# A change to a kernel

A Trainium2 kernel in raw Bass. Each change is traced through the code before it is run; then its result is given, and at the end why.

## The inputs

From the reference program:

~~~python
kernel_name = 'mk_adj_ffn_d4_adj_r2_9c57df'
~~~

The reference program's inputs, by name, type and shape:

~~~text
x: float32 [16, 512, 128]
adj: float32 [512, 512]
L0_gnn_Wg0: float32 [128, 128]
L0_gnn_bg0: float32 [128]
L0_gnn_Wg1: float32 [128, 128]
L0_gnn_bg1: float32 [128]
L0_gnn_Wih: float32 [4, 512, 128]
L0_gnn_Whh: float32 [4, 512, 128]
L0_gnn_bih: float32 [4, 512]
L0_gnn_bhh: float32 [4, 512]
L0_ffn_router_w1: float32 [128, 64]
L0_ffn_router_b1: float32 [64]
L0_ffn_router_w2: float32 [64, 6]
L0_ffn_router_b2: float32 [6]
L0_ffn_expert_w1: float32 [6, 128, 128]
L0_ffn_expert_b1: float32 [6, 128]
L0_ffn_expert_w2: float32 [6, 128, 128]
L0_ffn_expert_b2: float32 [6, 128]
L0_ffn_expert_w3: float32 [6, 128, 128]
L0_ffn_expert_b3: float32 [6, 128]
L1_gnn_W1: float32 [128, 128]
L1_gnn_b1: float32 [128]
L1_gnn_W2: float32 [128, 128]
L1_gnn_b2: float32 [128]
L1_ffn_W_fx: float32 [128, 512]
L1_ffn_b_fx: float32 [512]
L1_ffn_W_x: float32 [128, 512]
L1_ffn_b_x: float32 [512]
L1_ffn_W_slice: float32 [64, 64]
L1_ffn_b_slice: float32 [64]
L1_ffn_W_q: float32 [64, 64]
L1_ffn_W_k: float32 [64, 64]
L1_ffn_W_v: float32 [64, 64]
L1_ffn_W_out: float32 [512, 128]
L1_ffn_b_out: float32 [128]
L1_ffn_temperature: float32 [1, 8, 1, 1]
L2_gnn_W: float32 [128, 128]
L2_gnn_a: float32 [256, 1]
L2_ffn_router_w: float32 [32, 128]
L2_ffn_router_b: float32 [32]
L2_ffn_W1: float32 [32, 128, 32]
L2_ffn_b1: float32 [32, 32]
L2_ffn_W2: float32 [32, 32, 128]
L2_ffn_b2: float32 [32, 128]
L3_gnn_alpha_train: float32 [512]
L3_gnn_w: float32 [128, 128]
L3_gnn_d: float32 [128]
L3_gnn_fc_in_w: float32 [128, 128]
L3_gnn_fc_in_b: float32 [128]
L3_ffn_sW1: float32 [128, 128]
L3_ffn_sb1: float32 [128]
L3_ffn_sW2: float32 [128, 128]
L3_ffn_sb2: float32 [128]
L3_ffn_sW3: float32 [128, 128]
L3_ffn_sb3: float32 [128]
L3_ffn_eW1: float32 [4, 128, 128]
L3_ffn_eb1: float32 [4, 128]
L3_ffn_eW2: float32 [4, 128, 64]
L3_ffn_eb2: float32 [4, 64]
L3_ffn_eW3: float32 [4, 64, 128]
L3_ffn_eb3: float32 [4, 128]
L3_ffn_gW: float32 [128, 4]
L3_ffn_gb: float32 [4]
~~~

## The kernel

This version passes the check below. Parts that the changes do not touch are left out, as marked.

~~~python
from contextlib import ExitStack
import concourse.bass as bass
from concourse import mybir
F32 = mybir.dt.float32
U32 = mybir.dt.uint32
ALU = mybir.AluOpType
ACT = mybir.ActivationFunctionType
AX = mybir.AxisListType
N = 512
B = 16
D = 128
TILES = B * N // 128
class Shared:
    pass
class Common:
    def __init__(self, nc, ctx):
        self.nc = nc
        self.used = []
        self.psum = ctx.enter_context(nc.psum_tensor("banks", [128, 8, 512], F32))
        self.ident = self.sb(ctx, "ident", [128, 128])
        self.ones = self.sb(ctx, "ones", [128, 128])
    def sb(self, ctx, name, shape, dt=F32):
        return ctx.enter_context(self.nc.sbuf_tensor(name, shape, dt))
    def scope(self, ctx, stage):
        def sb(name, shape, dt=F32):
            return self.sb(ctx, f"{stage}_{name}", shape, dt)
        def sem(name):
            s = ctx.enter_context(self.nc.semaphore(f"{stage}_{name}"))
            self.used.append(s)
            return s
        self.used = []
        return sb, sem
    def block(self, ctx):
        ctx.callback(self.clear, list(self.used))
        return ctx.enter_context(self.nc.Block())
    def clear(self, used):
        if used:
            with self.nc.Block() as block:
                @block.sync
# ... lines 40 to 46 stand in the diff
        last = pe.matmul(out[:, b * 128:(b + 1) * 128], col[:, b:b + 1].broadcast_to([128, 128]), ident[:, :],
                         start=True, stop=True)
    return last
def rsqrt_step(v, y, x, tmp):
    v.tensor_tensor(tmp, y, y, ALU.mult)
    v.drain()
    v.tensor_tensor(tmp, tmp, x, ALU.mult)
    v.drain()
    v.tensor_scalar(tmp, tmp, -0.5, 1.5, ALU.mult, ALU.add)
    v.drain()
    v.tensor_tensor(y, y, tmp, ALU.mult)
    v.drain()
def laplacian_and_tridiagonal(nc, C, adj, adjT, G):
    with ExitStack() as ctx:
# ... lines 61 to 66 stand in the diff
        onehot = sb("onehot", [128, 4, N])
        ident4 = G.ident4
# ... lines 69 to 98 stand in the diff
            sp.dma_start(adj_sb[:, :, :], adj.rearrange("(b p) n -> p b n", p=128)).then_inc(loaded, 16)
            sp.dma_start(adjT_sb[:, :, :], adjT.rearrange("(b p) n -> p b n", p=128)).then_inc(loaded, 16)
            sp.dma_start(G.X[:, :, :], G.x_dram.rearrange("(t p) d -> p t d", p=128)).then_inc(x_loaded, 16)
            sp.wait_ge(x_loaded, 16)
        @block.gpsimd
        def _(pool):
            pool.memset(C.ident[:, :], 0.0)
            pool.memset(C.ones[:, :], 1.0)
            pool.memset(below[:, :, :], 1.0)
            pool.memset(onehot[:, :, :], 0.0)
            pool.memset(ident4[:, :, :], 0.0)
            pool.drain()
            pool.affine_select(out=C.ident[:, :], in_=C.ident[:, :], compare_op=ALU.not_equal, fill=1.0,
                               base=0, pattern=[[-1, 128]], channel_multiplier=1)
            pool.affine_select(out=below[:, :, :], in_=below[:, :, :], compare_op=ALU.is_gt, fill=0.0,
                               base=-1, pattern=[[128, 4], [-1, N]], channel_multiplier=1)
            pool.affine_select(out=onehot[:, :, :], in_=onehot[:, :, :], compare_op=ALU.not_equal, fill=1.0,
                               base=-1, pattern=[[128, 4], [-1, N]], channel_multiplier=1)
# ... lines 117 to 186 stand in the diff
            last.then_inc(diag_summed, 1)
        @block.scalar
# ... lines 189 to 204 stand in the diff
            v.wait_ge(loaded, 32)
            v.wait_ge(masks_made, 1)
            tt(work[:, :, :], adj_sb[:, :, :], ident4[:, :, :], ALU.mult)
            v.tensor_reduce(deg[:, :], adj_sb[:, :, :], AX.X, ALU.add)
            v.tensor_reduce(rsum[:, :], adjT_sb[:, :, :], AX.X, ALU.add)
            d()
            v.tensor_reduce(diag[:, :], work[:, :, :], AX.X, ALU.add)
            tt(deg[:, :], deg[:, :], rsum[:, :], ALU.add)
            d()
            tt(rsum[:, :], deg[:, :], diag[:, :], ALU.subtract)
            d()
            ts(pos[:, :], rsum[:, :], 0.0, None, ALU.is_gt)
            ts(deg[:, :], rsum[:, :], 1e-30, None, ALU.max)
            d().then_inc(deg_ready, 1)
            v.wait_ge(deg_root, 1)
            v.reciprocal(dinv[:, :], dinv[:, :])
            d()
            rsqrt_step(v, dinv[:, :], deg[:, :], diag[:, :])
            tt(dinv[:, :], dinv[:, :], pos[:, :], ALU.mult)
            tt(adj_sb[:, :, :], adj_sb[:, :, :], adjT_sb[:, :, :], ALU.add)
            d().then_inc(dinv_ready, 1)
            for b in range(4):
                ts(work[:, b, :], ident4[:, b, :], rsum[:, b:b + 1], None, ALU.mult)
# ... lines 228 to 301 stand in the diff
            v.tensor_copy(G.DB[:, :], P8[:, 4, :])
LEVELS = 6
LEAF = N >> (LEVELS - 1)
EPS = 2.0 ** -24
SECTIONS = 12
FINE = 5
FLOOR = 2.0 ** -50
GROUP = 6
# ... lines 310 to 312 left out
NB = N // LEAF
def lane_blocks(n):
    out = []
    for g in range(4):
        step = min(n, 128)
        for p in range(0, 128, step):
            out.append((p, p + step, g, (128 * g + p) // n))
    return out
def level_matrices(nc, C, G):
    with ExitStack() as ctx:
        sb, sem = C.scope(ctx, "lvl")
# ... lines 324 to 328 left out
        def _(v):
            tt, ts, stt, d = v.tensor_tensor, v.tensor_scalar, v.scalar_tensor_tensor, v.drain
            stt(ab[:, :], G.EB[:, :], -1.0, G.EB[:, :], ALU.mult, ALU.max)
            d()
            v.tensor_reduce(m[:, 0:1], ab[:, :], AX.X, ALU.max)
# ... lines 334 to 336 left out
            v.tensor_reduce(m[:, 1:2], ab[:, :], AX.X, ALU.max)
# ... lines 338 to 342 left out
            v.reciprocal(inv[:, :], inv[:, :])
            d()
            ts(G.DA[:, 0, :], G.DB[:, :], inv[:, :], None, ALU.mult)
            ts(G.EA[:, 0, :], G.EB[:, :], inv[:, :], None, ALU.mult)
# ... lines 347 to 349 left out
            for lv in range(1, LEVELS):
# ... lines 351 to 354 left out
                tt(G.DA[:, lv, n - 1:N:2 * n], G.DA[:, lv, n - 1:N:2 * n], ab[:, n - 1:N:2 * n], ALU.subtract)
                tt(G.DA[:, lv, n:N:2 * n], G.DA[:, lv, n:N:2 * n], ab[:, n - 1:N:2 * n], ALU.subtract)
                v.memset(G.EA[:, lv, n - 1:N:2 * n], 0.0)
                d()
            ts(ab[:, :], G.EA[:, 0, :], 0.0, None, ALU.is_ge)
# ... lines 360 to 368 left out
class Level:
    def __init__(self, C, ctx, lv):
        self.lv, self.n = lv, N >> lv
        self.al = C.sb(ctx, f"al{lv}", [128, self.n, 4])
        self.lo = C.sb(ctx, f"lo{lv}", [128, 4])
        self.width = C.sb(ctx, f"width{lv}", [128, 1])
def level_rows(lv):
    if lv == 0:
        return 0, N // 2
    o = sum((N >> i) // 2 + 1 for i in range(1, lv))
    return o, o + (N >> lv) // 2
def bracket_all(nc, C, G, levels, scratch):
    J, CE = SECTIONS, 16
    W = CE * J
    LOW = len(levels) - 1
# ... lines 384 to 392 left out
    with ExitStack() as ctx:
        sb, sem = C.scope(ctx, "st")
        BF = mybir.dt.bfloat16
        dm, em = sb("d", [128, HALF + 2]), sb("e", [128, HALF + 2])
        ring = sb("ring", [128, RING, W])
        first_row = sb("first", [128, W])
        sgn = sb("sgn", [128, 8, 2, W], BF)
# ... lines 400 to 410 left out
        tot = sb("tot", [128, LOW, W])
        x = sb("x", [128, LOW, CE, J])
        under = sb("under", [128, CE, W])
        le = under[:, 0:LOW, :].rearrange("p s (c j) -> p s c j", j=J)
        kk, kk2, lo, red = (sb(n, [128, LOW, CE]) for n in ("kk", "kk2", "lo", "red"))
# ... lines 416 to 422 left out
        add = sb("add", [128, 7, 128], BF)
# ... lines 424 to 429 left out
        P8 = C.psum
# ... lines 431 to 448 left out
        def row(t):
# ... lines 450 to 501 left out
        def _(pe):
# ... lines 503 to 513 left out
            def run(base, ebase):
                for c in range(PAIRS + 1):
                    if c < PAIRS:
# ... lines 517 to 521 left out
                        if c == 0:
                            for bank in (3, 4, 5):
                                pe.matmul(P8[:, bank, :], add[:, NONE, :], flat(add[:, 0:4, :]), start=True, stop=False,
                                          skip_group_check=True)
                        before = sgn[:, (c - 1) % 8, 1, :] if c else sgn0[:, :]
                        pe.matmul(sums(c), add[:, EACH, :], flat(sgn[:, c % 8, :, :]), start=True, stop=False,
                                  skip_group_check=True)
                        pe.matmul(sums(c)[:, 0:W], add[:, EACH, :], before, start=False, stop=True,
                                  skip_group_check=True)
                        pe.matmul(sums(c)[:, W:2 * W], add[:, EACH, :], sgn[:, c % 8, 0, :], start=False, stop=True,
                                  skip_group_check=True).then_inc(summed, 1)
# ... lines 533 to 556 left out
        def _(act):
            def run(base):
                for c in range(PAIRS + 1):
                    if c < PAIRS:
                        r = 2 * c % RING
                        act.wait_ge(pair_made, base + c + 1)
                        act.activation(sgn[:, c % 8, :, :], ring[:, r:r + 2, :], ACT.Sign).then_inc(signed, 1)
# ... lines 564 to 767 left out
def level_vectors(nc, C, G, L):
    n, lv = L.n, L.lv
    al, lo, width = L.al, L.lo, L.width
    with ExitStack() as ctx:
        sb, sem = C.scope(ctx, f"ev{lv}")
# ... lines 773 to 777 left out
        red = sb("red", [128, 4])
        nrm = sb("nrm", [128, 4])
        tmp4 = sb("tmp4", [128, 4])
        iota_made = sem("iota_made")
        norm2_ready, norm_ready = sem("norm2_ready"), sem("norm_ready")
# ... lines 783 to 788 left out
        def _(act):
            act.wait_ge(norm2_ready, 1)
            act.activation(nrm[:, :], red[:, :], ACT.Sqrt).then_inc(norm_ready, 1)
        @block.vector
        def _(v):
# ... lines 794 to 875 left out
            d().then_inc(norm2_ready, 1)
            v.memset(G.ZR[:, :, :], 0.0)
            v.wait_ge(norm_ready, 1)
# ... lines 879 to 884 left out
def leaf_eigenpairs(nc, C, G, scratch):
    M = LEAF
    with ExitStack() as ctx:
        sb, sem = C.scope(ctx, "leaf")
        de = sb("de", [NB, 2, M])
        flip, sgf, nsgf = (sb(n, [NB, 1]) for n in ("flip", "sgf", "nsgf"))
        D = sb("d", [NB, M])
        E2 = sb("e2", [NB, M + 1])
        SE = sb("se", [NB, M - 1])
        Z, Zt, CZ, SZ, CUR = (sb(n, [NB, M, M]) for n in ("z", "zt", "cz", "sz", "cur"))
        turn = sb("turn", [NB, M])
        prod, f15, dead, first, last, on, on2, fm, non = (
            sb(n, [NB, M - 1]) for n in ("prod", "f15", "dead", "first", "last", "on", "on2", "fm", "non"))
# ... lines 898 to 906 left out
        gs, dn, dn2, e2n, ss, ssm, sen, zeros = (
# ... lines 908 to 941 left out
        def _(act):
            with act.Fori(0, ROUNDS) as rd:
                act.wait_ge(shift_asked, rd + 1)
                act.activation(rout[:, :], rin[:, :], ACT.Sqrt).then_inc(shift_rooted, 1)
                act.wait_ge(bulk_asked, rd + 1)
                act.activation(rt32[:, :], sq[:, :], ACT.Sqrt).then_inc(bulk_rooted, 1)
# ... lines 948 to 1185 left out
        last = pe.transpose(out[:, b * 128:(b + 1) * 128], src[:, b, g * 128:(g + 1) * 128], ident[:, :])
    return last
def level_signs(nc, C, G, lv):
    n = N >> lv
    nb = N // n
    leaf = lv == LEVELS - 1
    with ExitStack() as ctx:
        sb, sem = C.scope(ctx, f"sg{lv}")
        P8 = C.psum
# ... lines 1195 to 1197 left out
        turned, cols_copied = sem("turned"), sem("cols_copied")
        if not leaf:
# ... lines 1200 to 1205 left out
            T, prod, tau2, S, it, P = (sb(x, [128, N]) for x in ("T", "prod", "tau2", "S", "it", "P"))
# ... lines 1207 to 1217 left out
        def _(pe):
            for g in range(4):
                transposed(pe, P8[:, g, :], G.ZR, C.ident, g).then_inc(turned, 1)
# ... lines 1221 to 1223 left out
            as_row(pe, P8[:, 5, :], G.ZP, C.ident).then_inc(rows_ready, 1)
# ... lines 1225 to 1244 left out
        def _(act):
            for g in range(4):
                act.wait_ge(turned, g + 1)
                act.copy(cols[:, g, :], P8[:, g, :]).then_inc(cols_copied, 1)
            if leaf:
                return
            for g in range(4):
                act.wait_ge(tau_ready, g + 1)
                act.activation(it[:, :], tau2[:, :], ACT.Sqrt).then_inc(tau_rooted, 1)
        @block.vector
        def _(v):
            def tt(*a):
                v.tensor_tensor(*a)
                v.drain()
            def ts(*a):
                v.tensor_scalar(*a)
                v.drain()
            def stt(*a):
                v.scalar_tensor_tensor(*a)
                v.drain()
            def dot(out, a, b):
                v.tensor_tensor_reduce(junk[:, :], a, b, 1.0, 0.0, ALU.mult, ALU.add, out)
                v.drain()
            def copy(o, a):
                v.tensor_copy(o, a)
                v.drain()
# ... lines 1271 to 1356 left out
def back_transform(nc, C, G):
    with ExitStack() as ctx:
        sb, sem = C.scope(ctx, "back")
        P8 = C.psum
# ... lines 1361 to 1364 left out
        S = sb("S", [128, 4, 128])
        SU = sb("SU", [128, 4, 128])
        T = sb("T", [128, 4, 128])
        Tt = sb("Tt", [128, 4, 128])
        X = sb("X", [128, 4, 128])
        Y = sb("Y", [128, N])
        Y2 = sb("Y2", [128, N])
        U, UT, V = G.U, G.UT, G.V
        masks_made = sem("masks_made")
# ... lines 1374 to 1384 left out
        def _(pool):
# ... lines 1386 to 1405 left out
            pool.drain().then_inc(masks_made, 1)
        @block.tensor
        def _(pe):
            as_row(pe, P8[:, 4, :], G.SG, C.ident).then_inc(sign_row, 1)
# ... lines 1410 to 1460 left out
        def _(v):
# ... lines 1462 to 1473 left out
            v.wait_ge(masks_made, 1)
# ... lines 1475 to 1514 left out
        G.ident4 = C.sb(ctx, "ident4", [128, 4, N])
        G.V = C.sb(ctx, "V", [128, 4, N])
        G.TAU = C.sb(ctx, "TAU", [128, N])
        G.EB = C.sb(ctx, "EB", [128, N])
        G.DB = C.sb(ctx, "DB", [128, N])
        G.DA = C.sb(ctx, "DA", [128, LEVELS, N])
        G.EA = C.sb(ctx, "EA", [128, LEVELS, N])
        G.CUT = C.sb(ctx, "CUT", [128, LEVELS, N])
        G.ZR = C.sb(ctx, "ZR", [128, 4, N])
        G.LAM = C.sb(ctx, "LAM", [128, 4])
        G.LAMP = C.sb(ctx, "LAMP", [128, 4])
        G.ZP = C.sb(ctx, "ZP", [128, 4])
        G.SG = C.sb(ctx, "SG", [128, 4])
        G.SGP = C.sb(ctx, "SGP", [128, 4])
        G.ZTP = C.sb(ctx, "ZTP", [128, 4, N])
# ... lines 1530 to 1543 left out
class Normalised:
    def __init__(self, nc, C, G, sb, sem, bank=7, turn=True):
        self.C, self.G, self.bank, self.turn = C, G, bank, turn
# ... lines 1547 to 1585 left out
    def root(self, act, b):
        act.wait_ge(self.var_ready, b + 1)
        act.activation(self.sd[:, :], self.var[:, :], ACT.Sqrt).then_inc(self.sd_ready, 1)
    def turned(self, act, b):
        if self.turn:
            act.wait_ge(self.xt_turned, b + 1)
            act.copy(self.xt[:, :], self.C.psum[:, self.bank, :]).then_inc(self.xt_ready, 1)
def flat(ap):
    return ap.rearrange("p a b -> p (a b)")
def gnn_lstm(nc, C, G, W):
    with ExitStack() as ctx:
        sb, sem = C.scope(ctx, "l0g")
        P8 = C.psum
# ... lines 1599 to 1611 left out
        loaded, sums_ready, sums_copied, bias_ready = (
            sem(n) for n in ("loaded", "sums_ready", "sums_copied", "bias_ready"))
# ... lines 1614 to 1629 left out
        def _(pe):
# ... lines 1631 to 1633 left out
            last.then_inc(sums_ready, 1)
# ... lines 1635 to 1670 left out
        def _(act):
            act.wait_ge(sums_ready, 1)
            act.copy(sums[:, :], P8[0:1, 0, :]).then_inc(sums_copied, 1)
            act.wait_ge(bias_ready, 1)
            def batch(b, ahead):
                ln.turned(act, b)
                act.wait_ge(agg_ready, b + 1)
                act.copy(agg[:, :], P8[:, 0, :]).then_inc(agg_copied, 1)
# ... lines 1679 to 1681 left out
                act.copy(flat(y2[:, :, :]), P8[:, 2, :]).then_inc(y2_ready, 1)
# ... lines 1683 to 1686 left out
                for i, (p, k, nw) in enumerate(STEPS):
                    act.wait_ge(gates_ready, b * NS + i + 1)
                    for g in range(4):
                        last = act.activation(gate[g][:, 0:nw], P8[:, 4 + g, 0:nw], ACT.Tanh if g == 2 else ACT.Sigmoid,
                                              bias=bih[:, p - 1, g:g + 1])
# ... lines 1692 to 1737 left out
def mixture(nc, C, G, W, stage, hidden, E, dims):
    X = len(dims)
    with ExitStack() as ctx:
        sb, sem = C.scope(ctx, stage)
        P8 = C.psum
# ... lines 1743 to 1757 left out
        m4, q4, p1, p2, e4 = (sb(n, [128, TQ]) for n in ("m4", "q4", "p1", "p2", "e4"))
        h1 = [sb(f"h1{i}", [128, TOK]) for i in range(2)]
        h2 = [sb(f"h2{i}", [128, TOK]) for i in range(2)]
        part = sb("part", [128, TQ, D])
# ... lines 1762 to 1819 left out
        def _(act):
            act.wait_ge(loaded, 16 * len(loads))
            def batch(b, ahead):
                ln.turned(act, b)
                if hidden:
                    act.wait_ge(rh_ready, b + 1)
                    act.activation(rh[:, :], P8[0:hidden, 7, :], ACT.Relu, bias=rb1[:, :]).then_inc(rh_active, 1)
                for i in range(X + 1):
                    if i < X:
                        d1 = dims[i][0]
                        act.wait_ge(lin1, b * X + i + 1)
                        act.activation(h1[i % 2][0:d1, :], P8[0:d1, i % 2, :], ACT.Relu,
                                       bias=b12[0:d1, 0, i:i + 1]).then_inc(act1, 1)
# ... lines 1833 to 1850 left out
        def _(v):
            def tt(*a):
                v.tensor_tensor(*a)
                v.drain()
            def ts(*a):
                v.tensor_scalar(*a)
                v.drain()
            def red(o, a, op):
# ... lines 1859 to 1911 left out
def gnn_spectral(nc, C, G, W):
    with ExitStack() as ctx:
        sb, sem = C.scope(ctx, "l1g")
        P8 = C.psum
        ln = Normalised(nc, C, G, sb, sem, turn=False)
        w1, w2 = sb("w1", [128, D]), sb("w2", [128, D])
        b1, b2 = sb("b1", [128, 1]), sb("b2", [1, D])
# ... lines 1919 to 1951 left out
        def _(act):
            act.wait_ge(loaded, 64)
            def batch(b, ahead):
                ln.turned(act, b)
                act.wait_ge(agg_ready, b + 1)
                act.copy(agg[:, :], P8[:, 0, :]).then_inc(agg_copied, 1)
                act.wait_ge(lin1_ready, b + 1)
                act.activation(h[:, :], P8[:, 1, :], ACT.Relu, bias=b1[:, :]).then_inc(h_ready, 1)
                act.wait_ge(lin2_ready, b + 1)
                act.copy(flat(o[:, :, :]), P8[:, 2, :]).then_inc(o_ready, 1)
# ... lines 1962 to 1983 left out
def slice_attention(nc, C, G, W):
    HEADS, DH, SL = 8, 64, 64
    HS = HEADS * SL
    with ExitStack() as ctx:
        sb, sem = C.scope(ctx, "l1f")
        P8 = C.psum
# ... lines 1990 to 1996 left out
        rt = sb("rt", [128, HEADS])
# ... lines 1998 to 2007 left out
        (logits_ready, shifted, exped, w_ready, st_ready, st_copied, tok_ready, tok_copied, qkv_ready, qk_copied,
         v_copied, dots_ready, dots_shifted, dots_exped, att_ready, att_turned, attT_copied, os_ready, os_copied,
         ow_ready, ow_copied, wt_turned, wt_copied, y_ready) = (
            sem(n) for n in ("logits_ready", "shifted", "exped", "w_ready", "st_ready", "st_copied", "tok_ready",
# ... lines 2012 to 2025 left out
        def _(pe):
# ... lines 2027 to 2031 left out
            pe.matmul(P8[:, 2, 0:HEADS], C.ones[0:1, :], temp[:, :], start=True, stop=True).then_inc(folded, 1)
            pe.wait_ge(wlog_ready, 1)
            with pe.Fori(0, B) as b:
# ... lines 2035 to 2040 left out
                pe.wait_ge(w_ready, b + 1)
# ... lines 2042 to 2071 left out
                last.then_inc(dots_ready, 1)
# ... lines 2073 to 2097 left out
        def _(act):
            def batch(b, ahead):
# ... lines 2100 to 2109 left out
                act.copy(vv[:, :], P8[0:64, 1, :]).then_inc(v_copied, 1)
# ... lines 2111 to 2113 left out
                act.copy(attT[:, :], P8[0:64, 3, :]).then_inc(attT_copied, 1)
                act.wait_ge(os_ready, b + 1)
                act.copy(osT[:, :], P8[0:64, 4, :]).then_inc(os_copied, 1)
# ... lines 2117 to 2127 left out
        def _(v):
            def tt(*a):
                v.tensor_tensor(*a)
                v.drain()
            def ts(*a):
                v.tensor_scalar(*a)
                v.drain()
            def red(o, a, op):
# ... lines 2136 to 2143 left out
            def heads(a):
# ... lines 2145 to 2150 left out
            def batch(b, ahead):
# ... lines 2152 to 2161 left out
                v.drain().then_inc(w_ready, 1)
# ... lines 2163 to 2176 left out
                v.wait_ge(dots_ready, b + 1)
# ... lines 2178 to 2198 left out
def graph_attention(nc, C, G, W):
    with ExitStack() as ctx:
        sb, sem = C.scope(ctx, "l2g")
        P8 = C.psum
# ... lines 2203 to 2213 left out
        part = sb("part", [128, TQ, D])
        loaded, folded, wa_ready, lin_ready, lin_copied, e_ready, att_ready, turned, turn_copied, y_ready = (
# ... lines 2216 to 2225 left out
        def _(pe):
# ... lines 2227 to 2229 left out
            with pe.Fori(0, B) as b:
# ... lines 2231 to 2240 left out
                for j in range(4):
# ... lines 2242 to 2244 left out
                    last.then_inc(turned, 1)
# ... lines 2246 to 2252 left out
        def _(act):
            def batch(b, ahead):
# ... lines 2255 to 2266 left out
                for j in range(4):
                    act.wait_ge(turned, 4 * b + j + 1)
                    act.copy(attT[:, j, :], P8[:, 3 + j, :]).then_inc(turn_copied, 1)
# ... lines 2270 to 2275 left out
            def tt(*a):
                v.tensor_tensor(*a)
                v.drain()
# ... lines 2279 to 2309 left out
def routed_experts(nc, C, G, W):
    E, HE = 32, 32
    CH = E * HE // 128
    with ExitStack() as ctx:
        sb, sem = C.scope(ctx, "l2f")
        P8 = C.psum
        ln = Normalised(nc, C, G, sb, sem)
        rw, rb = sb("rw", [128, E]), sb("rb", [1, E])
        w1, b1 = sb("w1", [128, E * HE]), sb("b1", [128, CH])
# ... lines 2319 to 2321 left out
        oh = sb("onehot", [128, TQ, E])
# ... lines 2323 to 2326 left out
        loaded, masks_made, logits_ready, oh_ready, oh_turned, oh_copied, h_ready, h_active, masked, y_ready = (
            sem(n) for n in ("loaded", "masks_made", "logits_ready", "oh_ready", "oh_turned", "oh_copied", "h_ready",
# ... lines 2329 to 2336 left out
        def _(pool):
# ... lines 2338 to 2342 left out
            pool.drain().then_inc(masks_made, 1)
        @block.tensor
        def _(pe):
            pe.wait_ge(loaded, 16 * 6)
            pe.wait_ge(masks_made, 1)
# ... lines 2348 to 2375 left out
        def _(act):
            act.wait_ge(loaded, 16 * 6)
            def batch(b, ahead):
                ln.turned(act, b)
                act.wait_ge(oh_turned, b + 1)
                act.copy(ohT[:, :], P8[0:E, 1, :]).then_inc(oh_copied, 1)
                for c in range(CH):
# ... lines 2383 to 2385 left out
                    act.activation(hc[c % 2][:, :], P8[:, 2 + c % 2, :], ACT.Relu, bias=b1[:, c:c + 1]).then_inc(h_active, 1)
# ... lines 2387 to 2393 left out
        def _(v):
            v.wait_ge(masks_made, 1)
# ... lines 2396 to 2419 left out
def diffusion(nc, C, G, W):
    STEPS = 8
    DT = 1.0 / STEPS
    with ExitStack() as ctx:
        sb, sem = C.scope(ctx, "l3g")
        P8 = C.psum
# ... lines 2426 to 2436 left out
        h0_ready, state_ready, turned, h_copied, stepped = (
            sem(n) for n in ("h0_ready", "state_ready", "turned", "h_copied", "stepped"))
# ... lines 2439 to 2446 left out
        def _(pe):
            pe.wait_ge(loaded, 16 * 6)
            pe.matmul(P8[:, 0, :], C.ones[0:1, :], alpha[:, :], start=True, stop=True).then_inc(alpha_ready, 1)
# ... lines 2450 to 2452 left out
            with pe.Fori(0, B) as b:
# ... lines 2454 to 2456 left out
                with pe.Fori(0, STEPS) as s:
# ... lines 2458 to 2460 left out
                    last.then_inc(turned, 1)
# ... lines 2462 to 2469 left out
                last.then_inc(turned, 1)
        @block.scalar
        def _(act):
            act.wait_ge(alpha_ready, 1)
            act.activation(car[:, :], P8[:, 0, :], ACT.Sigmoid).then_inc(alpha_active, 1)
            def batch(b, ahead):
# ... lines 2476 to 2478 left out
                with act.Fori(0, STEPS) as s:
                    act.wait_ge(turned, b * SN + s + 1)
# ... lines 2481 to 2487 left out
            def tt(*a):
                v.tensor_tensor(*a)
                v.drain()
            def ts(*a):
                v.tensor_scalar(*a)
                v.drain()
# ... lines 2494 to 2528 left out
def store(nc, C, G, out):
    with ExitStack() as ctx:
        sb, sem = C.scope(ctx, "end")
        stored = sem("stored")
# ... lines 2533 to 2553 left out
        C = Common(nc, ctx)
        G = Shared()
        G.X = C.sb(ctx, "X", [128, TILES, D])
        G.U = C.sb(ctx, "U", [128, 4, N])
        G.UT = C.sb(ctx, "UT", [128, 4, N])
        scratch = nc.dram_tensor("scratch", (N, N), F32, kind="Internal").ap()
        G.x_dram = W["x"]
# ... lines 2561 to 2563 left out
def layouts(i):
    import numpy as np
    i = {k: np.asarray(a) for k, a in i.items()}
    def row(a):
# ... lines 2568 to 2622 left out
~~~

## The check

Each version is built for the chip and then run in the instruction-level simulator with its race detector on. The run must end, and the outputs must be finite and agree with the reference within bounds. A version can fail by a data race, a semaphore race, a deadlock, NaN or inf, wrong values, a read of memory that it has not written, or a refusal by the build. The simulator fills memory that was never written with NaN and refuses most reads of bytes that still belong to an earlier tile. The race detector takes semaphore waits and drains, with what follows from them, as order. Queue order serves between TensorE's matmuls and transposes, except in the row-tile case below; on another engine it does not order a compute instruction's write after an earlier compute instruction's read, whatever the distance. It also counts as data races, when nothing orders them, two engines on one PSUM bank and 32-partition quadrant, reads included; two matmuls from different row tiles of one tiling mode into one bank and quadrant; and two Pool instructions in which different Q7 cores both read or both write the same 16 partitions, the cores being counted from each operand's start partition. A wait on an engine's compute instruction covers its earlier compute instructions. Most reads of SBUF or PSUM bytes last written under another tensor's name are refused, padding included.

## Change 1, to the kernel above

~~~diff
--- before.py
+++ after.py
@@ -40,7 +40,7 @@
                 def _(sp):
                     for s in used:
                         sp.sem_clear(s)
-PHASES = [(b, 128 * b, min(128 * b + 128, N - 1)) for b in range(4)]
+PANEL = 16
 HALVES = [[(4, 0, 2), (7, 2, 4)], [(4, 1, 3), (7, 3, 4)], [(4, 2, 3), (7, 3, 4)], [(4, 3, 4)]]
 def as_row(pe, out, col, ident):
     for b in range(4):
@@ -61,6 +61,7 @@
         sb, sem = C.scope(ctx, "tri")
         P8 = C.psum
         PA = P8[:, 0:4, :]
+        ROW = P8[:, 4, :]
         adj_sb = sb("adj_rows", [128, 4, N])
         adjT_sb = sb("adj_cols", [128, 4, N])
         below = sb("below", [128, 4, N])
@@ -69,30 +70,50 @@
         work = sb("work", [128, 4, N])
         deg, dinv, pos, diag, rsum = (sb(n, [128, 4]) for n in ("deg", "dinv", "pos", "diag", "rsum"))
         dinv_row = sb("dinv_row", [128, N])
-        junk4, cm, vcur, pcol = (sb(n, [128, 4]) for n in ("junk4", "cm", "vcur", "pcol"))
-        ok, vt, wcur, junk5 = (sb(n, [128, 4]) for n in ("ok", "vt", "wcur", "junk5"))
+        cur, under, u, p, q4, g, ak, nb, nbm, scr, scm, junk4 = (
+            sb(n, [128, 4]) for n in ("cur", "under", "u", "p", "q4", "g", "ak", "nb", "nbm", "scr", "scm", "junk4"))
+        hot = [sb(f"hot{i}", [128, 4]) for i in range(2)]
         tiny = sb("tiny", [128, 1])
-        part = sb("part", [128, 2])
-        tot = sb("tot", [128, 2])
-        nrm2, nrm, pvp = (sb(n, [128, 1]) for n in ("nrm2", "nrm", "pvp"))
+        tails = sb("tails", [128, 1])
+        pair_p, pair_s = sb("pair_p", [128, 1]), sb("pair_s", [128, 1])
         sc = sb("sc", [128, 12])
-        vrow = sb("vrow", [128, N])
-        lrow = sb("lrow", [64, N])
-        rrow = sb("rrow", [64, N])
+        Z = sb("Z", [128, 4, PANEL, 2])
+        Zs = sb("Zs", [128, 4, PANEL, 2])
+        prod = sb("prod", [128, 4, 2, 2 * PANEL])
+        red = sb("red", [128, 4, 2])
+        row = sb("row", [128, N])
+        lrow = sb("lrow", [2 * PANEL, N])
+        rrow = sb("rrow", [2 * PANEL, N])
+        raw = sb("raw", [128, N, 2])
+        n2r, rt, dn = (sb(n, [128, N]) for n in ("n2r", "rt", "dn"))
         loaded = sem("adj_loaded")
         masks_made = sem("masks_made")
         x_loaded = sem("x_loaded")
-        deg_ready, deg_root, dinv_ready, dinv_row_ready, lap_ready = (
-            sem(n) for n in ("deg_ready", "deg_root", "dinv_ready", "dinv_row_ready", "lap_ready"))
-        parts_ready, sums_ready = sem("parts_ready"), sem("sums_ready")
+        deg_ready, deg_root, dinv_ready, dinv_row_ready, lap_ready, lap_placed = (
+            sem(n) for n in ("deg_ready", "deg_root", "dinv_ready", "dinv_row_ready", "lap_ready", "lap_placed"))
+        cur_ready, tails_ready, sums_ready, row_ready = (
+            sem(n) for n in ("cur_ready", "tails_ready", "sums_ready", "row_ready"))
+        row_copied = sem("row_copied")
         norm2_ready, norm_ready = sem("norm2_ready"), sem("norm_ready")
-        v_ready, vrow_ready, vrow_copied = sem("v_ready"), sem("vrow_ready"), sem("vrow_copied")
-        pv_ready, pv_summed, w_ready = sem("pv_ready"), sem("pv_summed"), sem("w_ready")
-        wrow_ready, lrow_copied, rrow_copied = sem("wrow_ready"), sem("lrow_copied"), sem("rrow_copied")
-        vrows_placed, stored = sem("vrows_placed"), sem("stored")
-        head_updated, rest_updated = sem("head_updated"), sem("rest_updated")
+        chain_ready, applied, pair_ready, pair_turned = (
+            sem(n) for n in ("chain_ready", "applied", "pair_ready", "pair_turned"))
+        dots_ready, p_parts, p_summed, s_parts, s_summed = (
+            sem(n) for n in ("dots_ready", "p_parts", "p_summed", "s_parts", "s_summed"))
+        panel_turned, panel_copied, flushed, raw_copied = (
+            sem(n) for n in ("panel_turned", "panel_copied", "flushed", "raw_copied"))
         diag_ready, diag_summed = sem("diag_ready"), sem("diag_summed")
-        nz, sgn, be, den, rden, rbe, tau, e_k, fix, tau2 = (sc[:, i:i + 1] for i in range(10))
+        n2, root, iroot, y, root2 = (sc[:, i:i + 1] for i in (0, 1, 2, 3, 11))
+        bb, rr, sr = sc[:, 4:6], sc[:, 6:8], sc[:, 8:10]
+        beta, sigma, rbeta, srb = sc[:, 5:6], sc[:, 8:9], sc[:, 9:10], sc[:, 10:11]
+        alr, ssr = P8[:, 5, 0:1], P8[:, 5, 1:2]
+        P_sum, S_sum = P8[:, 5, 4:5], P8[:, 5, 5:6]
+        PANELS = [(0, 8, PANEL), (1, 8, PANEL), (2, 8, PANEL), (3, 7, PANEL), (3, 1, PANEL - 1)]
+        def before(i):
+            return (sum(n for _, n, _ in PANELS[:i]), sum(n * (4 - ph) for ph, n, _ in PANELS[:i]))
+        def leaves(i):
+            return i in (0, 1, 2, 4)
+        def column(m, ph, k):
+            return m[:, ph:4, bass.ds(k, 1)].rearrange("p b o -> p (b o)")
         block = C.block(ctx)
         @block.sync
         def _(sp):
@@ -117,70 +138,82 @@
             pool.affine_select(out=ident4[:, :, :], in_=ident4[:, :, :], compare_op=ALU.not_equal, fill=1.0,
                                base=0, pattern=[[128, 4], [-1, N]], channel_multiplier=1)
             pool.memset(tiny[:, :], 1e-37)
-            pool.memset(lrow[:, :], 0.0)
-            pool.memset(rrow[:, :], 0.0)
+            pool.memset(Z[:, :, :, :], 0.0)
+            pool.memset(Zs[:, :, :, :], 0.0)
+            pool.memset(raw[:, :, :], 0.0)
             pool.memset(G.V[:, :, :], 0.0)
-            pool.memset(G.EB[:, :], 0.0)
-            pool.memset(G.TAU[:, :], 0.0)
             pool.drain().then_inc(masks_made, 1)
-            pool.nop().then_inc(stored, 1)
-            for ph, k0, k1 in PHASES:
-                with pool.Fori(k0, k1) as k:
-                    pool.wait_ge(v_ready, k + 1)
-                    pool.tensor_copy(G.V[:, ph:4, bass.ds(k, 1)].rearrange("p b o -> p (b o)"), vcur[:, ph:4])
-                    pool.tensor_copy(G.TAU[:, bass.ds(k, 1)], tau)
-                    pool.tensor_copy(G.EB[:, bass.ds(k, 1)], e_k)
-                    pool.drain().then_inc(stored, 1)
-                    pool.wait_ge(vrow_copied, k + 1)
-                    pool.nop(nofuse=True)
-                    pool.tensor_scalar(lrow[0:1, 128 * ph:N], vrow[0:1, 128 * ph:N], -1.0, None, ALU.mult)
-                    pool.tensor_copy(rrow[32:33, 128 * ph:N], vrow[32:33, 128 * ph:N])
-                    pool.drain().then_inc(vrows_placed, 1)
         @block.tensor
         def _(pe):
             pe.wait_ge(masks_made, 1)
             pe.wait_ge(dinv_ready, 1)
-            as_row(pe, P8[:, 4, :], dinv, C.ident).then_inc(dinv_row_ready, 1)
+            as_row(pe, ROW, dinv, C.ident).then_inc(dinv_row_ready, 1)
             pe.wait_ge(lap_ready, 1)
             for b in range(4):
                 last = pe.matmul(PA[:, b, :], C.ident[:, :], work[:, b, :], start=True, stop=True)
-                if b == 2:
-                    last.then_inc(rest_updated, 1)
-            last.then_inc(head_updated, 1)
-            def update(ph, c0, c1):
-                for b in range(ph, 4):
-                    last = pe.matmul(PA[:, b, c0:c1], lrow[0:33, b * 128:(b + 1) * 128], rrow[0:33, c0:c1],
-                                     start=False, stop=True, skip_group_check=True)
+            last.then_inc(lap_placed, 1)
+            def turned(b, n):
+                for bank, z in ((7, Z), (6, Zs)):
+                    last = pe.matmul(P8[0:2 * n, bank, b * 128:(b + 1) * 128],
+                                     z[:, b, 0:n, :].rearrange("p j t -> p (j t)"), C.ident[:, :], start=True, stop=True)
                 return last
-            def column(ph, k, first):
-                c = 128 * ph
-                pe.wait_ge(parts_ready, k + 1)
-                pe.matmul(P8[:, 5, 0:2], C.ones[:, :], part[:, :], start=True, stop=True).then_inc(sums_ready, 1)
-                if ph < 3 and not first:
-                    update(ph, c + 128, N).then_inc(rest_updated, 1)
-                pe.wait_ge(v_ready, k + 1)
+            def update(b, n, c0, c1):
+                return pe.matmul(PA[:, b, c0:c1], lrow[0:2 * n, b * 128:(b + 1) * 128], rrow[0:2 * n, c0:c1],
+                                 start=False, stop=True, skip_group_check=True)
+            def step(i, ph, q, j):
+                k = q * PANEL + (before(i)[0] * PANEL + j)
+                own, c = range(ph, 4), 128 * ph
+                heads = range(ph, min(ph + 2, 4))
+                pe.wait_ge(cur_ready, k + 1)
+                for b in heads:
+                    pe.matmul(alr, hot[j % 2][:, b:b + 1].broadcast_to([128, 128]), cur[:, b:b + 1],
+                              start=(b == heads[0]), stop=(b == heads[-1]))
+                pe.wait_ge(tails_ready, k + 1)
+                pe.matmul(ssr, C.ones[:, :], tails[:, :], start=True, stop=True).then_inc(sums_ready, 1)
                 for bank, b0, b1 in HALVES[ph]:
                     for b in range(b0, b1):
-                        last = pe.matmul(P8[:, bank, b * 128:(b + 1) * 128], vcur[:, b:b + 1].broadcast_to([128, 128]),
+                        last = pe.matmul(P8[:, bank, b * 128:(b + 1) * 128], cur[:, b:b + 1].broadcast_to([128, 128]),
                                          C.ident[:, :], start=True, stop=True)
-                    last.then_inc(vrow_ready, 1)
-                pe.wait_ge(pv_ready, k + 1)
-                pe.matmul(P8[:, 5, 4:5], C.ones[:, :], pvp[:, :], start=True, stop=True).then_inc(pv_summed, 1)
-                pe.wait_ge(w_ready, k + 1)
-                for b in range(ph, 4):
-                    last = pe.matmul(P8[0:64, 6, b * 128:(b + 1) * 128], wcur[:, b:b + 1].broadcast_to([128, 64]),
-                                     C.ident[:, :], start=True, stop=True)
-                last.then_inc(wrow_ready, 1)
-                pe.wait_ge(vrows_placed, k + 1)
-                pe.wait_ge(lrow_copied, k + 1)
-                pe.wait_ge(rrow_copied, k + 1)
-                update(ph, c, c + 128).then_inc(head_updated, 1)
-            for ph, k0, k1 in PHASES:
-                column(ph, k0, True)
-                with pe.Fori(k0 + 1, k1) as k:
-                    column(ph, k, False)
-                if ph < 3:
-                    update(ph, 128 * ph + 128, N).then_inc(rest_updated, 1)
+                    last.then_inc(row_ready, 1)
+                pe.wait_ge(pair_turned, k + 1)
+                pe.nop(nofuse=True)
+                if j == 0:
+                    pe.wait_ge(row_copied, k + 1)
+                    pe.nop(nofuse=True)
+                    for b in own:
+                        last = turned(b, PANEL)
+                    last.then_inc(panel_turned, 1)
+                    panels = q + (before(i)[0] + sum(leaves(h) for h in range(i)) + 1)
+                    pe.wait_ge(panel_copied, panels)
+                    pe.nop(nofuse=True)
+                    for b in own:
+                        update(b, PANEL, c, N).then_inc(flushed, 1)
+                else:
+                    for b in own:
+                        pe.matmul(P8[:, 6, 2 * j:4 * j], cur[:, b:b + 1].broadcast_to([128, 128]),
+                                  Zs[:, b, 0:j, :].rearrange("p j t -> p (j t)"), start=(b == ph), stop=(b == 3))
+                    for b in heads:
+                        last = pe.matmul(P8[:, 6, 0:2 * j], hot[j % 2][:, b:b + 1].broadcast_to([128, 128]),
+                                         Zs[:, b, 0:j, :].rearrange("p j t -> p (j t)"),
+                                         start=(b == heads[0]), stop=(b == heads[-1]))
+                    last.then_inc(dots_ready, 1)
+                pe.wait_ge(p_parts, k + 1)
+                pe.matmul(P_sum, C.ones[:, :], pair_p[:, :], start=True, stop=True).then_inc(p_summed, 1)
+                pe.wait_ge(s_parts, k + 1)
+                pe.matmul(S_sum, C.ones[:, :], pair_s[:, :], start=True, stop=True).then_inc(s_summed, 1)
+            for i, (ph, count, n) in enumerate(PANELS):
+                with pe.Fori(0, count) as q:
+                    for j in range(n):
+                        step(i, ph, q, j)
+                if leaves(i):
+                    done = before(i)[0] + count
+                    pe.wait_ge(pair_turned, min(done * PANEL, N - 1) + 1)
+                    pe.nop(nofuse=True)
+                    turned(ph, n).then_inc(panel_turned, 1)
+                    pe.wait_ge(panel_copied, done + sum(leaves(h) for h in range(i)) + 1)
+                    pe.nop(nofuse=True)
+                    last = update(ph, n, 128 * ph, 128 * ph + 128)
+            last.then_inc(lap_placed, 1)
             pe.wait_ge(diag_ready, 1)
             for b in range(4):
                 last = pe.matmul(P8[:, 4, :], C.ones[:, :], work[:, b, :], start=(b == 0), stop=(b == 3))
@@ -189,16 +222,41 @@
         def _(act):
             act.wait_ge(deg_ready, 1)
             act.activation(dinv[:, :], deg[:, :], ACT.Sqrt).then_inc(deg_root, 1)
-            for ph, k0, k1 in PHASES:
-                with act.Fori(k0, k1) as k:
-                    act.wait_ge(norm2_ready, k + 1)
-                    act.activation(nrm[:, :], nrm2[:, :], ACT.Sqrt, bias=tiny[:, :]).then_inc(norm_ready, 1)
-                    for i, (bank, b0, b1) in enumerate(HALVES[ph]):
-                        act.wait_ge(vrow_ready, 2 * k + i + 1 if ph < 3 else k + k0 + 1)
-                        last = act.copy(vrow[:, b0 * 128:b1 * 128], P8[:, bank, b0 * 128:b1 * 128])
-                    last.then_inc(vrow_copied, 1)
-                    act.wait_ge(wrow_ready, k + 1)
-                    act.mul(lrow[32:33, 128 * ph:N], P8[32:33, 6, 128 * ph:N], -1.0).then_inc(lrow_copied, 1)
+            act.wait_ge(masks_made, 1)
+            act.nop().then_inc(pair_turned, 1)
+            def rows_copied(n, c0, c1):
+                act.mul(lrow[0:2 * n, c0:c1], P8[0:2 * n, 6, c0:c1], -1.0)
+                act.copy(rrow[0:2 * n, c0:c1], P8[0:2 * n, 7, c0:c1]).then_inc(panel_copied, 1)
+            def step(i, ph, q, j):
+                k = q * PANEL + (before(i)[0] * PANEL + j)
+                own = slice(ph, 4)
+                act.wait_ge(norm2_ready, k + 1)
+                act.activation(root, n2, ACT.Sqrt, bias=tiny[:, :]).then_inc(norm_ready, 1)
+                act.copy(raw[:, bass.ds(k, 1), :].rearrange("p o t -> p (o t)"), P8[:, 5, 0:2])
+                for h, (bank, b0, b1) in enumerate(HALVES[ph]):
+                    act.wait_ge(row_ready, 2 * k + h + 1 if ph < 3 else k + 128 * ph + 1)
+                    last = act.copy(row[:, b0 * 128:b1 * 128], P8[:, bank, b0 * 128:b1 * 128])
+                last.then_inc(row_copied, 1)
+                if j == 0:
+                    act.wait_ge(panel_turned, q + (before(i)[0] + sum(leaves(h) for h in range(i)) + 1))
+                    rows_copied(PANEL, 128 * ph, N)
+                act.wait_ge(chain_ready, k + 1)
+                act.copy(hot[(j + 1) % 2][:, own], column(onehot, ph, k + 1))
+                act.mul(scr[:, own], under[:, own], srb)
+                act.mul(Z[:, own, j, 0], u[:, own], sigma)
+                act.mul(Zs[:, own, j, 1], u[:, own], sigma)
+                act.copy(column(G.V, ph, k), u[:, own]).then_inc(applied, 1)
+                act.wait_ge(pair_ready, k + 1)
+                act.copy(Zs[:, own, j, 0], Z[:, own, j, 1]).then_inc(pair_turned, 1)
+            for i, (ph, count, n) in enumerate(PANELS):
+                with act.Fori(0, count) as q:
+                    for j in range(n):
+                        step(i, ph, q, j)
+                if leaves(i):
+                    act.wait_ge(panel_turned, before(i)[0] + count + sum(leaves(h) for h in range(i)) + 1)
+                    rows_copied(n, 128 * ph, 128 * ph + 128)
+            act.wait_ge(norm2_ready, N)
+            act.activation(rt[:, :], n2r[:, :], ACT.Sqrt, bias=tiny[:, :]).then_inc(norm_ready, 1)
         @block.vector
         def _(v):
             tt, ts, stt, d = v.tensor_tensor, v.tensor_scalar, v.scalar_tensor_tensor, v.drain
@@ -228,74 +286,130 @@
             d()
             stt(work[:, :, :], adj_sb[:, :, :], -0.5, work[:, :, :], ALU.mult, ALU.add)
             v.wait_ge(dinv_row_ready, 1)
-            v.tensor_copy(dinv_row[:, :], P8[:, 4, :])
+            v.tensor_copy(dinv_row[:, :], ROW)
             d()
             for b in range(4):
                 stt(work[:, b, :], work[:, b, :], dinv[:, b:b + 1], dinv_row[:, :], ALU.mult, ALU.mult)
             d().then_inc(lap_ready, 1)
-            alr, ssr = tot[:, 0:1], tot[:, 1:2]
-            def column(ph, k):
-                own = slice(ph, 4)
-                Ak, Ok, Bk = (m[:, ph:4, bass.ds(k, 1)].rearrange("p b o -> p (b o)") for m in (PA, onehot, below))
-                tt(junk4[:, own], Ak, Ok, ALU.mult)
-                tt(cm[:, own], Ak, Bk, ALU.mult)
-                tt(ok[:, own], Ok, Ok, ALU.mult)
-                d()
-                v.tensor_reduce(part[:, 0:1], junk4[:, own], AX.X, ALU.add)
-                v.tensor_tensor_reduce(junk5[:, own], cm[:, own], cm[:, own], 1.0, 0.0, ALU.mult, ALU.add,
-                                       part[:, 1:2])
-                d().then_inc(parts_ready, 1)
+            v.tensor_copy(hot[0][:, :], onehot[:, :, 0])
+            tt(under[:, :], work[:, :, 0], below[:, :, 0], ALU.mult)
+            tt(cur[:, :], work[:, :, 0], onehot[:, :, 0], ALU.mult)
+            d()
+            tt(cur[:, :], cur[:, :], under[:, :], ALU.add)
+            v.tensor_tensor_reduce(junk4[:, :], under[:, :], under[:, :], 1.0, 0.0, ALU.mult, ALU.add, tails[:, :])
+            v.wait_ge(lap_placed, 1)
+            d().then_inc(cur_ready, 1)
+            d().then_inc(tails_ready, 1)
+            def dot(a, b, out, own):
+                v.tensor_tensor_reduce(junk4[:, own], a, b, 1.0, 0.0, ALU.mult, ALU.add, out[:, :])
+            def step(i, ph, q, j):
+                k = q * PANEL + (before(i)[0] * PANEL + j)
+                own, c = slice(ph, 4), 128 * ph
+                nb4 = 4 - ph
+                Ok, Bk, Bn, Ac = column(onehot, ph, k), column(below, ph, k), column(below, ph, k + 1), column(PA, ph, k + 1)
                 v.wait_ge(sums_ready, k + 1)
-                v.tensor_copy(tot[:, :], P8[:, 5, 0:2])
-                d()
-                stt(nrm2[:, :], alr, alr, ssr, ALU.mult, ALU.add)
+                ts(n2, alr, alr, ssr, ALU.mult, ALU.add)
                 d().then_inc(norm2_ready, 1)
-                ts(sgn, alr, 0.0, None, ALU.is_ge)
-                ts(nz, ssr, 0.0, -1.0, ALU.is_gt, ALU.mult)
-                d()
-                ts(sgn, sgn, -1.0, 0.5, ALU.mult, ALU.add)
                 v.wait_ge(norm_ready, k + 1)
-                v.reciprocal(fix, nrm[:, :])
-                d()
-                stt(fix, nrm2[:, :], fix, nrm[:, :], ALU.mult, ALU.add)
-                d()
-                tt(be, sgn, fix, ALU.mult)
-                d()
-                v.wait_ge(stored, k + 1)
-                tt(den, alr, be, ALU.subtract)
-                v.reciprocal(rbe, be)
-                d()
-                v.reciprocal(rden, den)
-                stt(tau, den, rbe, nz, ALU.mult, ALU.mult)
-                stt(e_k, den, nz, alr, ALU.mult, ALU.add)
-                d()
-                stt(vcur[:, own], cm[:, own], rden, ok[:, own], ALU.mult, ALU.add)
-                tt(tau2, tau, tau, ALU.mult)
-                d().then_inc(v_ready, 1)
-                stt(vt[:, own], vcur[:, own], -0.5, tau2.broadcast_to([128, 4 - ph]), ALU.mult, ALU.mult)
-                v.wait_ge(rest_updated, k + 1) if ph < 3 else None
-                v.wait_ge(vrow_copied, k + 1)
+                v.reciprocal(iroot, root)
+                d()
+                stt(root2, n2, iroot, root, ALU.mult, ALU.add)
+                d()
+                stt(root2.bitcast(U32), alr.bitcast(U32), 0x80000000, root2.bitcast(U32), ALU.bitwise_and, ALU.bitwise_or)
+                d()
+                ts(beta, root2, 0.5, None, ALU.mult)
+                d()
+                stt(bb[:, 0:1], alr, beta, beta, ALU.add, ALU.mult)
+                stt(u[:, own], Ok, beta, cur[:, own], ALU.mult, ALU.add)
+                d()
+                v.reciprocal(rr, bb)
+                d()
+                stt(sr, ssr.broadcast_to([128, 2]), 0.0, rr, ALU.is_gt, ALU.mult)
+                d()
+                tt(srb, sigma, rbeta, ALU.mult)
+                d().then_inc(chain_ready, 1)
+                v.wait_ge(row_copied, k + 1)
                 for b in range(ph, 4):
-                    v.tensor_tensor_reduce(work[:, b, 128 * ph:N], PA[:, b, 128 * ph:N], vrow[:, 128 * ph:N],
-                                           1.0, 0.0, ALU.mult, ALU.add, pcol[:, b:b + 1])
-                d()
-                v.tensor_tensor_reduce(junk4[:, own], pcol[:, own], vcur[:, own], 1.0, 0.0, ALU.mult, ALU.add,
-                                       pvp[:, :])
-                d().then_inc(pv_ready, 1)
-                ts(pcol[:, own], pcol[:, own], tau, None, ALU.mult)
-                d()
-                v.wait_ge(pv_summed, k + 1)
-                stt(wcur[:, own], vt[:, own], P8[:, 5, 4:5], pcol[:, own], ALU.mult, ALU.add)
-                d().then_inc(w_ready, 1)
-                v.wait_ge(wrow_ready, k + 1)
-                v.tensor_copy(rrow[0:1, 128 * ph:N], P8[0:1, 6, 128 * ph:N]).then_inc(rrow_copied, 1)
-            for ph, k0, k1 in PHASES:
-                if ph:
-                    v.wait_ge(rest_updated, k0 + 1)
-                with v.Fori(k0, k1) as k:
-                    v.wait_ge(head_updated, k + 1)
-                    column(ph, k)
-            v.wait_ge(head_updated, N)
+                    if j == 0:
+                        v.wait_ge(flushed, q * nb4 + (before(i)[1] + b - ph + 1))
+                    v.tensor_tensor_reduce(work[:, b, c:N], PA[:, b, c:N], row[:, c:N],
+                                           1.0, 0.0, ALU.mult, ALU.add, q4[:, b:b + 1])
+                if j:
+                    v.wait_ge(dots_ready, q * (PANEL - 1) + (before(i)[0] * (PANEL - 1) + j))
+                    tt(prod[:, own, :, 0:2 * j], Z[:, own, 0:j, :].rearrange("p b j t -> p b (j t)").unsqueeze(2)
+                       .broadcast_to([128, nb4, 2, 2 * j]),
+                       P8[:, 6, 0:4 * j].rearrange("p (s n) -> p s n", s=2).unsqueeze(1)
+                       .broadcast_to([128, nb4, 2, 2 * j]), ALU.mult)
+                    d()
+                    v.tensor_reduce(red[:, own, :], prod[:, own, :, 0:2 * j], AX.X, ALU.add)
+                    d()
+                    tt(ak[:, own], Ac, red[:, own, 0], ALU.subtract)
+                    d()
+                    stt(g[:, own], ak[:, own], beta, red[:, own, 1], ALU.mult, ALU.subtract)
+                    dot(ak[:, own], u[:, own], pair_p, own)
+                    d().then_inc(p_parts, 1)
+                    tt(p[:, own], q4[:, own], g[:, own], ALU.add)
+                    d()
+                else:
+                    v.tensor_copy(ak[:, own], Ac)
+                    d()
+                    dot(ak[:, own], u[:, own], pair_p, own)
+                    stt(p[:, own], ak[:, own], beta, q4[:, own], ALU.mult, ALU.add)
+                    d().then_inc(p_parts, 1)
+                dot(p[:, own], u[:, own], pair_s, own)
+                d().then_inc(s_parts, 1)
+                stt(nb[:, own], p[:, own], rbeta, ak[:, own], ALU.mult, ALU.subtract)
+                v.wait_ge(applied, k + 1)
+                tt(scm[:, own], scr[:, own], Bn, ALU.mult)
+                v.wait_ge(p_summed, k + 1)
+                ts(y, P_sum, sigma, None, ALU.mult)
+                d()
+                stt(nb[:, own], under[:, own], y, nb[:, own], ALU.mult, ALU.add)
+                d()
+                tt(nbm[:, own], nb[:, own], Bn, ALU.mult)
+                tt(nb[:, own], nb[:, own], Bk, ALU.mult)
+                d()
+                v.wait_ge(s_summed, k + 1)
+                ts(y, S_sum, sigma, -0.5, ALU.mult, ALU.mult)
+                stt(cur[:, own], scr[:, own], S_sum, nb[:, own], ALU.mult, ALU.subtract)
+                stt(under[:, own], scm[:, own], S_sum, nbm[:, own], ALU.mult, ALU.subtract)
+                d().then_inc(cur_ready, 1)
+                dot(under[:, own], under[:, own], tails, own)
+                d().then_inc(tails_ready, 1)
+                stt(Z[:, own, j, 1], u[:, own], y, p[:, own], ALU.mult, ALU.add)
+                d().then_inc(pair_ready, 1)
+            for i, (ph, count, n) in enumerate(PANELS):
+                with v.Fori(0, count) as q:
+                    for j in range(n):
+                        step(i, ph, q, j)
+            al, ss = raw[:, :, 0], raw[:, :, 1]
+            v.wait_ge(pair_turned, N)
+            tt(n2r[:, :], al, al, ALU.mult)
+            d()
+            tt(n2r[:, :], n2r[:, :], ss, ALU.add)
+            d()
+            d().then_inc(norm2_ready, 1)
+            v.wait_ge(norm_ready, N)
+            v.reciprocal(dn[:, :], rt[:, :])
+            d()
+            tt(dn[:, :], dn[:, :], n2r[:, :], ALU.mult)
+            d()
+            tt(rt[:, :], rt[:, :], dn[:, :], ALU.add)
+            d()
+            stt(rt[:, :].bitcast(U32), al.bitcast(U32), 0x80000000, rt[:, :].bitcast(U32), ALU.bitwise_and, ALU.bitwise_or)
+            d()
+            ts(rt[:, :], rt[:, :], 0.5, None, ALU.mult)
+            d()
+            tt(dn[:, :], rt[:, :], al, ALU.add)
+            d()
+            stt(n2r[:, :], ss, 0.0, dn[:, :], ALU.is_gt, ALU.mult)
+            tt(dn[:, :], dn[:, :], rt[:, :], ALU.mult)
+            d()
+            tt(G.EB[:, :], al, n2r[:, :], ALU.subtract)
+            v.reciprocal(dn[:, :], dn[:, :])
+            d()
+            stt(G.TAU[:, :], ss, 0.0, dn[:, :], ALU.is_gt, ALU.mult)
+            v.wait_ge(lap_placed, 2)
             tt(work[:, :, :], PA[:, :, :], ident4[:, :, :], ALU.mult)
             d().then_inc(diag_ready, 1)
             v.wait_ge(diag_summed, 1)
~~~

### Trace

1. The diff, hunk by hunk.
   - `PHASES` goes and `PANEL = 16` arrives.
   - `ROW` names bank 4.
   - Buffers: `vrow`, `part`, `tot`, `nrm` and others go. `Z`, `Zs`, `prod`, `red`, `row`, `raw`, `n2r`, `rt`, `dn`, `hot`, `tails` and others arrive. `alr`/`ssr` become PSUM views of bank 5 columns 0 and 1, `P_sum`/`S_sum` columns 4 and 5.
   - Semaphores are renamed and extended; `PANELS`, `before`, `leaves` and `column` are helpers.
   - Pool: only memsets remain, on `Z`, `Zs`, `raw` and `G.V`. The memsets of `G.EB` and `G.TAU` and the store loop go.
   - PE: per-step sums (bank 5), row (4, 7), dots (6), and panel transposes (6, 7) flushed into banks 0-3.
   - ACT: square root, `raw` copy, row copies, panel copies, `hot`/`scr`/`Z`/`Zs`/`G.V`.
   - Vector: the start, a step loop and a vectorised tail that fills `EB` and `TAU`.

2. Trip counts. The counts are 8·16·3 + 7·16 + 15 = 511, so k runs 0..510. `before(i)[0]` is 0, 8, 16, 24, 31; `before(i)[1]` is 0, 32, 56, 72, 79. `column(onehot, ph, k + 1)` reaches index 511, inside 512. The last panel ends at k = 31·16+14 = 510.

3. Do the panel semaphores balance? `panel_turned` rises once at each j = 0 and once per leave. ACT waits for q+0+0+1 in the first panel, 9 at the first leave, and 8+1+1 = 10 at the first panel of phase 1. The last leave is 31+1+3+1 = 36, which is 32 panels plus 4 leaves. `flushed` in phase 1, q = 0, b = 1 wants 33, after 32 increments from phase 0. They balance.

4. Can the end waits be met? `pair_turned` starts with the nop's 1, so the value after k = 510 is 512. PE waits `min(512, 511) + 1` = 512 and Vector waits N = 512. `norm2_ready` gets 511 plus one tail increment, 512. `norm_ready` likewise. `lap_placed` reaches 2. No wait is unreachable.

5. Per-step cycle, k = 0. Vector raises `cur_ready` and `tails_ready`; PE raises `sums_ready`; Vector raises `norm2_ready`; ACT raises `norm_ready`. PE waits `pair_turned` 1, given by the nop, and `row_copied` 1. It then transposes `Z`, ACT copies, and PE flushes. Vector gets `chain_ready` out before it waits `row_copied`. Then `applied`, `p_summed`, `s_summed` and `pair_ready` follow. No cycle appears.

6. Are first reads covered? `hot[0]` is written by Vector, `hot[1]` by ACT after `chain_ready` 1. `Z`/`Zs` are zeroed before `masks_made`, which PE, ACT and Vector wait for. `raw[:, 511, :]` stays 0 from the memset. In the tail that column has rt = 0.5·3.2e-19, dn about 2.5e-38, reciprocal about 4e37, finite, and times 0. `G.EB` and `G.TAU` are written over their full [128, N], so losing the memsets is harmless.

7. Arithmetic. `onehot` column k marks row k+1, so `hot[j % 2]` at step k picks the pivot and also row k+1 of `Zs`, which the column k+1 needs. At k = 127 the row is 128, block 1, covered by `heads` 0..1. `Z` holds (σu, w) and `Zs` holds (w, σu), so Z·Zs gives the symmetric pair. No wrong index is found.

8. PSUM groups. In bank 5 the `alr` group closes before `ssr` starts, and the later sums are single matmuls. In bank 6 the columns 2j:4j close before 0:2j start. The Trainium skill's PSUM page says a `first_mm` clears bits and not data, so closed results survive. Banks 0-3 keep accumulating with `start=False`, onto bits set by the identity placement.

9. Panel flush against reads. Vector waits for `flushed` block by block, so PE writes bank b+1 while Vector reads bank b: different banks. ACT reads bank 6 before bank 7 and PE holds until `panel_copied`. These close.

10. Bank 5, reader against reader. Vector: `v.wait_ge(norm_ready, k + 1)`, `v.reciprocal(iroot, root)`, then `stt(root2.bitcast(U32), alr.bitcast(U32), ...)`, `stt(bb[:, 0:1], alr, beta, beta, ...)` and `stt(sr, ssr.broadcast_to([128, 2]), ...)`. All three read P8[:, 5, ...] on 128 partitions. ACT: `act.wait_ge(norm2_ready, k + 1)`, `act.activation(root, n2, ACT.Sqrt...).then_inc(norm_ready, 1)`, then `act.copy(raw[...], P8[:, 5, 0:2])`. Does anything order that copy with the three reads? `norm_ready` fires on the square root, before the copy. Vector's next wait on ACT is `row_copied`, after all three reads. ACT's next wait on Vector is `chain_ready`, after the copy. For k = 0, both sides are free once `norm_ready` is 1. No edge joins them.

11. Is a read against a read harmless? The Trainium skill's PSUM page says that ScalarE and VectorE reading one bank and quadrant together raise a collision, reads included, and the check counts it. The removed code copied the sums to `tot` first and had no ACT read of bank 5. The first `ts(n2, alr, alr, ssr, ...)` read is safe, since `norm2_ready` follows its drain. The three later reads are not.

12. Other bank 5 pairs. The `P_sum` matmul waits for `p_parts`, which follows Vector's `row_copied` wait, so it is after ACT's copy. The next `alr` write waits for `cur_ready`, behind `applied`. Those close.

13. Build side. `tt(prod, Z, P8[:, 6, ...])` has one PSUM tensor input, as do the `stt` lines on `alr`; pointer scalars do not count. ACT and Vector may read PSUM. The sign transfer uses bitwise operations on U32 views. Buffer growth is about 12 KiB in this stage, beside stages with larger buffers; the full sum cannot be formed from printed lines. No refusal is seen.

14. Weighing. The waits balance and the values look right. The unordered pair on bank 5 exists at every step, the first included, whatever the timing, so a reported PSUM bank conflict is forecast at k = 0.

Verdict before the run: it fails with a data race (chance of passing: 8 in 100).

### Result

The version failed with a data race.

~~~text
PsumBankConflict: PSUM bank conflict (core 0): DVE READ(banks) and the earlier Activation READ(banks) both use PSUM bank 5, partitions 0-31, and nothing orders them: the earlier instruction is Activation instruction #3 and engine DVE is only synchronized with Activation instructions through #2.
Prior Instruction I-1671 : ACT TensorCopy out=[dt.float32@tri_raw_set:R[Activation_tmp_1676][[1024, 128], [1, 2]]] in=[dt.float32@banks_set+2560:[[4096, 128], [1, 2]]] 
Current Instruction I-4169 : DVE TensorScalarPtr out=[dt.uint32@tri_sc_set+11:[[12, 128], [1, 1]]] in=[dt.uint32@banks_set+2560:[[4096, 128], [1, 1]], 2147483648, dt.uint32@tri_sc_set+11:[[12, 128], [1, 1]]] op0=AluOpType.bitwise_and reverse0=False op1=AluOpType.bitwise_or reverse1=False apply_transpose=False is_tensor_scalar_addr=False is_scalar_tensor_tensor=True is_tensor_tensor_scan=False negate_second_output=False 
~~~

## Trying a fix

Step 10 found it: I-1671 is ACT's `raw` copy from bank 5, I-4169 Vector's sign transfer, synchronised only through #2, the square root. Copying first supplies the edge. Same slips elsewhere: the `S_sum` matmul against the `P_sum` read, and undrained overwrites of just-read `nb` and `dn`.

~~~diff
--- before.py
+++ after.py
@@ -232,6 +232,6 @@
                 own = slice(ph, 4)
                 act.wait_ge(norm2_ready, k + 1)
+                act.copy(raw[:, bass.ds(k, 1), :].rearrange("p o t -> p (o t)"), P8[:, 5, 0:2])
                 act.activation(root, n2, ACT.Sqrt, bias=tiny[:, :]).then_inc(norm_ready, 1)
-                act.copy(raw[:, bass.ds(k, 1), :].rearrange("p o t -> p (o t)"), P8[:, 5, 0:2])
                 for h, (bank, b0, b1) in enumerate(HALVES[ph]):
                     act.wait_ge(row_ready, 2 * k + h + 1 if ph < 3 else k + 128 * ph + 1)
@@ -363,4 +363,5 @@
                 tt(scm[:, own], scr[:, own], Bn, ALU.mult)
                 v.wait_ge(p_summed, k + 1)
+                v.wait_ge(s_summed, k + 1)
                 ts(y, P_sum, sigma, None, ALU.mult)
                 d()
@@ -368,7 +369,7 @@
                 d()
                 tt(nbm[:, own], nb[:, own], Bn, ALU.mult)
+                d()
                 tt(nb[:, own], nb[:, own], Bk, ALU.mult)
                 d()
-                v.wait_ge(s_summed, k + 1)
                 ts(y, S_sum, sigma, -0.5, ALU.mult, ALU.mult)
                 stt(cur[:, own], scr[:, own], S_sum, nb[:, own], ALU.mult, ALU.subtract)
@@ -404,4 +405,5 @@
             d()
             stt(n2r[:, :], ss, 0.0, dn[:, :], ALU.is_gt, ALU.mult)
+            d()
             tt(dn[:, :], dn[:, :], rt[:, :], ALU.mult)
             d()
~~~

`norm_ready` now covers the `raw` copy, so Vector's three reads follow it. Waiting for `s_summed` before reading `P_sum` puts both PE writes first; `s_parts` is raised earlier, so no cycle forms. The drains order the writes after the reads. No count or buffer changes. The remaining risk is another conflict or a numerical error that the first stop hid in this large rewrite. Chance of passing: 79 in 100.

The patched version passed the check.

The run confirms the patch as a whole on the check; the patched version was not run on a chip. Reordering the copy cures the reported fault and keeps ScalarE's `raw` copy. The square root now queues behind that copy, and the `P_sum` read no longer overlaps the `S_sum` matmul. The kept `p_summed` wait is redundant beside `s_summed`. The moved wait and the two drains follow the printed rules, but no run tested them alone.

## Why change 1 failed

The rule, from the message and the Trainium skill's PSUM page: two engines may not be on one bank and quadrant unordered, reads included. Before the change VectorE copied the sums to `tot` and ScalarE read nothing in bank 5.

The second pair falls under the same rule with a write: `s_parts` rises before `ts(y, P_sum, sigma, None, ALU.mult)`, so TensorE may write bank 5 during that read. The drains rest on the check's other rule, that queue order on VectorE does not order a write after an earlier read. Neither was reported by a run.

A chip can be affected too: that page measures read against read raising `PSUM_COLLISION`, mostly with wrong data. On a given run it depends on overlap.

The trace in hindsight. The forecast before the first run was right, by the right cause. Step 10 decided it, and step 11 gave the rule.

Step 1 is false in "Pool: only memsets remain, on `Z`, `Zs`, `raw` and `G.V`": the `affine_select` lines and `pool.memset(tiny[:, :], 1e-37)` also stay.

Step 12, titled "Other bank 5 pairs", ends "Those close" yet omits the `S_sum` matmul against the `P_sum` read, which nothing ordered. In the patched version the read waits for `s_summed`.

The trace also does not look at VectorE overwriting what it has just read: `nb` after `nbm`, and `dn` after `n2r` in the tail.

The counts in steps 2 to 4 recompute correctly: 511 steps, 36 for the last `panel_turned` wait, 33 for `flushed`, 512 at the end. The patched version keeps those lines, so its pass settles the doubts about deadlock and values on the check. Step 13 left the space total open, and the patched version, with the same buffers, was built.

To carry over. When a change lets a second engine read a PSUM bank and quadrant, check that waits order its read before or after each access of the first engine there, reads included; here it was enough to put the read before the increment that the first engine waits for. Where two sums share a bank and quadrant, check that the second matmul is ordered with the read of the first.
